# A change to a kernel

A Trainium2 kernel in Tile for eight cores. Each change is traced through the code before it is run; then its result is given, and at the end why.

## The inputs

From the reference program:

~~~python
kernel_name = 'mk_metaformer_d1_conv_nhwc256_r2_977fab'
~~~

The reference program's inputs, by name, type and shape, before any split over the cores:

~~~text
x: bfloat16 [4, 32, 32, 128]
L0_conv_w_offset: bfloat16 [3, 3, 128, 27]
L0_conv_b_offset: bfloat16 [27]
L0_conv_filt: bfloat16 [128, 128, 3, 3]
L0_ffn_gate_w: bfloat16 [128, 8]
L0_ffn_gate_b: bfloat16 [8]
L0_ffn_W1: bfloat16 [8, 128, 256]
L0_ffn_b1: bfloat16 [8, 256]
L0_ffn_W2: bfloat16 [8, 256, 128]
L0_ffn_b2: bfloat16 [8, 128]
~~~

## The kernel

This version passes the check below.

~~~python
import numpy as np
import concourse.bass as bass
from concourse import mybir
F32 = mybir.dt.float32
BF16 = mybir.dt.bfloat16
F16 = mybir.dt.float16
ALU = mybir.AluOpType
ACT = mybir.ActivationFunctionType
CORES = 8
TILES = 4
CHUNKS = 6
E = 8
def input_shard_spec():
    return {"x": (("core_a", "core_b"), None, None, None)}
def kernel(tc, ins, outs):
    nc = tc.nc
    out = outs[0]
    x = ins["x"].rearrange("b h w c -> (b h w) c")
    p = np.arange(128)
    a, w = p // 32, p % 32
    base = np.zeros((128, 27), np.float32)
    base[:, 0:9] = (a + 2)[:, None]
    base[:, 9:18] = w[:, None] + (np.arange(9) % 3)[None, :] - 1
    tie = np.tile(-1e-6 * np.arange(8, dtype=np.float32), (128, 1))
    const_np = np.concatenate(
        [
            np.eye(128, dtype=np.float32),
            base,
            np.tile(np.arange(32, dtype=np.float32), (128, 1)),
            tie,
            a[:, None],
            a[:, None] + 4,
            np.ones((128, 1)),
        ],
        axis=1,
    ).astype(np.float32)
    const_dram = nc.inline_tensor(np.ascontiguousarray(const_np), name="const_tab")
    flags_np = np.zeros((2, 128, 2), np.float32)
    flags_np[0, :, 0] = np.where(p < 64, 1e-6, 3e38)
    flags_np[1, :, 0] = np.where(p < 64, 3e38, 1e-6)
    flags_np[1, :, 1] = 16
    flags_dram = nc.inline_tensor(flags_np.reshape(256, 2), name="flag_tab")
    zeros_dram = nc.inline_tensor(np.zeros((1, 1024), np.float32), name="zero_tab")
    with (
        tc.sbuf_pool(name="cst", bufs=1) as cst,
        tc.sbuf_pool(name="wk", bufs=2) as wk,
        tc.sbuf_pool(name="big", bufs=1) as big,
        tc.psum_pool(name="pA", bufs=2) as pA,
        tc.psum_pool(name="pB", bufs=4) as pB,
        tc.psum_pool(name="pO", bufs=2) as pO,
    ):
        nc.scalar.preload_act_table(ACT.Gelu)
        xg = big.tile([128, 4, 2, 128], BF16, name="xg")
        nc.sync.dma_start(
            out=xg[:].rearrange("p g e c -> p g (e c)"), in_=x.rearrange("(g p e) c -> p g (e c)", p=128, e=2)
        )
        filt = cst.tile([128, 1152], BF16, name="filt")
        nc.sync.dma_start(out=filt[:], in_=ins["L0_conv_filt"].rearrange("f c i j -> f (c i j)"))
        half = nc.sync.partition_id() % 2
        vhalf = nc.vector.partition_id() % 2
        xl = big.tile([128, TILES, 128], BF16, name="xl")
        flags = cst.tile([128, 2], F32, name="flags")
        cf = cst.tile([128, 198], F32, name="cf")
        woff = cst.tile([128, 9, 27], BF16, name="woff")
        boff = cst.tile([128, 27], BF16, name="boff")
        gw = cst.tile([128, 8], BF16, name="gw")
        gbb = cst.tile([128, 8], BF16, name="gbb")
        gwb = cst.tile([128, 8], BF16, name="gwb")
        w1b = cst.tile([128, 8, 256], BF16, name="w1b")
        b2p = cst.tile([128, 128], BF16, name="b2p")
        w1 = cst.tile([128, 8, 256], BF16, name="w1")
        w2 = cst.tile([128, 8, 2, 128], BF16, name="w2")
        warm = cst.tile([128, 512], BF16, name="warm")
        nc.vector.memset(warm[:], 0.5)
        for i in range(10):
            pw = pB.tile([128, 512], F32, name="pw", tag="B")
            nc.tensor.matmul(pw[:], lhsT=warm[:, 0:128], rhs=warm[:], start=True, stop=True)
        def keep_warm(n):
            pw = pA.tile([128, 512], F32, name="pw2", tag="A")
            for _ in range(n):
                nc.tensor.matmul(pw[:], lhsT=warm[:, 0:128], rhs=warm[:], start=True, stop=True)
        nc.scalar.dma_start(out=cf[:], in_=const_dram[:, :])
        nc.sync.dma_start(out=flags[:], in_=flags_dram[bass.ds(half * 128, 128), :])
        nc.sync.dma_start(out=xl[:], in_=x[bass.ds(half * 512, 512), :].rearrange("(j p) c -> p j c", p=128))
        nc.scalar.dma_start(out=woff[:], in_=ins["L0_conv_w_offset"].rearrange("i j c o -> c (i j) o"))
        nc.scalar.dma_start(
            out=boff[:], in_=ins["L0_conv_b_offset"].rearrange("(a o) -> a o", a=1).broadcast_to([128, 27])
        )
        nc.sync.dma_start(out=w1[1:128], in_=ins["L0_ffn_W1"][:, 1:128, :].rearrange("e d h -> d e h"))
        nc.sync.dma_start(
            out=w1b[1:128],
            in_=ins["L0_ffn_W1"][:, 0:1, :].rearrange("e a h -> a e h").broadcast_to([127, 8, 256]),
        )
        nc.sync.dma_start(out=w1[0:1], in_=ins["L0_ffn_b1"].rearrange("(a e) h -> a e h", a=1))
        nc.sync.dma_start(
            out=w1b[0:1].rearrange("a e h -> a (e h)"), in_=zeros_dram[:, :].bitcast(BF16)
        )
        nc.sync.dma_start(out=gw[:], in_=ins["L0_ffn_gate_w"][:, :])
        nc.sync.dma_start(out=gwb[:], in_=ins["L0_ffn_gate_w"][0:1, :].broadcast_to([128, 8]))
        nc.sync.dma_start(
            out=gbb[:], in_=ins["L0_ffn_gate_b"].rearrange("(a o) -> a o", a=1).broadcast_to([128, 8])
        )
        nc.gpsimd.memset(b2p[:], 0.0)
        nc.sync.dma_start(out=b2p[0:8, :], in_=ins["L0_ffn_b2"][:, :])
        nc.sync.dma_start(out=w2[:], in_=ins["L0_ffn_W2"].rearrange("e (k h) d -> h e k d", k=2))
        ident = cst.tile([128, 128], F16, name="ident")
        identb = cst.tile([128, 128], BF16, name="identb")
        basec = cst.tile([128, 27], F32, name="basec")
        mhalf = cst.tile([128, 8], F32, name="mhalf")
        iota = cf[:, 155:187]
        lo_y, hi_y, ones = cf[:, 195:196], cf[:, 196:197], cf[:, 197:198]
        xT = [big.tile([128, CHUNKS * 128], F16, name=f"xT{i}") for i in range(3)]
        xTr = [v[:].rearrange("c (r w) -> c r w", w=32) for v in xT]
        EDGE = {0: slice(31, 32), 2: slice(0, 1)}
        Z = [[big.tile([128, 3, 128], F16, name=f"Z{ki}_{j}") for j in range(5)] for ki in range(3)]
        filtT = cst.tile([128, 9, 128], F16, name="filtT")
        SEQ = [1, 2, 0, 3]
        POS = {t: divmod(i, 2) for i, t in enumerate(SEQ)}
        offA = big.tile([128, TILES, 27], F32, name="offA")
        off = [offA[:, t] for t in range(TILES)]
        mkA = big.tile([128, TILES, 9], F32, name="mkA")
        okA = big.tile([128, TILES, 9], F32, name="okA")
        tres = [big.tile([128, 2, 128], F32, name=f"tres{q}") for q in range(2)]
        far = big.tile([128, TILES, 128], F16, name="far")
        xn2T = [big.tile([128, 2, 128], F16, name=f"xn2T{q}") for q in range(2)]
        xn2s = [big.tile([128, 128], F16, name=f"xn2_{t}") for t in range(TILES)]
        cwp = [big.tile([128, 2, 128], F16, name=f"cwp{q}") for q in range(2)]
        cw3 = big.tile([128, 8], F32, name="cw3")
        w1c = cst.tile([128, 8, 256], F16, name="w1c")
        gwc = cst.tile([128, 8], F16, name="gwc")
        gbt = cst.tile([128, 8], F32, name="gbt")
        nc.gpsimd.memset(mhalf[:], -0.5)
        for kj, col in EDGE.items():
            nc.gpsimd.memset(xTr[kj][:, :, col], 0.0)
        nc.gpsimd.tensor_copy(identb[:], cf[:, 0:128])
        def xgroup(g, e):
            return xg[:, bass.ds(vhalf * 2 + g if g < 2 else 2 - vhalf, 1), e, :].rearrange("p a c -> p (a c)")
        mv = [big.tile([128, 2, 2], F32, name=f"mv{g}") for g in range(3)]
        rs = [big.tile([128, 2], F32, name=f"rs{g}") for g in range(3)]
        xn = [big.tile([128, 2, 128], F16, name=f"xn{g}") for g in range(3)]
        pxs, sts = [None] * 3, [None] * 3
        def ln_stats(g):
            st = wk.tile([128, 2, 6], F32, name="st")
            for i in range(2):
                nc.vector.bn_stats(st[:, i, :], xgroup(g, i))
            sts[g] = st
        def ln_rstd(g):
            for i in range(2):
                nc.vector.bn_aggr(mv[g][:, i, :], sts[g][:, i, :])
            if g < 2:
                nc.vector.tensor_scalar_add(rs[g][:], mv[g][:, :, 1], 1e-6)
            else:
                nc.gpsimd.tensor_tensor(rs[g][:], mv[g][:, :, 1], flags[:, 0:1].to_broadcast([128, 2]), ALU.add)
            nc.gpsimd.tensor_tensor(rs[g][:], rs[g][:], mhalf[:, 0:2], ALU.pow)
        def ln_norm(g):
            for i in range(2):
                nc.vector.tensor_scalar(
                    xn[g][:, i, :], xgroup(g, i), mv[g][:, i, 0:1], rs[g][:, i : i + 1], ALU.subtract, ALU.mult
                )
        def ln_px(g):
            px = pB.tile([128, 2, 128], F16, name="px", tag="B")
            for i in range(2):
                nc.tensor.transpose(px[:, i, :], xn[g][:, i, :], ident[:])
            pxs[g] = px
        def ln_copy(g, copy):
            px = pxs[g]
            def put(kj, at, n, q):
                copy(
                    xT[kj][:, at : at + n].rearrange("c (q e) -> c e q", e=2), px[:, :, q : q + n // 2]
                )
            if g < 2:
                for kj in (0, 2, 1):
                    put(kj, 128 + 256 * g, 256, 0)
                    if kj != 1:
                        nc.gpsimd.memset(xTr[kj][:, 4 + 8 * g : 12 + 8 * g, EDGE[kj]], 0.0)
            else:
                for kj in (0, 2):
                    put(kj, 96, 32, 112)
                    put(kj, 640, 32, 0)
                    nc.gpsimd.memset(xTr[kj][:, 3:21:17, EDGE[kj]], 0.0)
                put(1, 0, 128, 64)
                put(1, 640, 128, 0)
        def filt_transposes():
            fv = filt[:].rearrange("f (c k) -> f k c", k=9)
            for g in range(3):
                pt = pB.tile([128, 3, 128], BF16, name="pt", tag="B")
                for k in range(3):
                    nc.tensor.transpose(pt[:, k, :], fv[:, 3 * g + k, :], identb[:])
                nc.scalar.copy(filtT[:, 3 * g : 3 * g + 3, :], pt[:])
        def make_off(ts):
            n = len(range(TILES)[ts])
            po = pO.tile([128, n, 27], F32, name="po", tag="O")
            for i, t in enumerate(range(TILES)[ts]):
                for k in range(9):
                    ki, kj = divmod(k, 3)
                    r = 4 * t + 3 + ki
                    nc.tensor.matmul(
                        po[:, i, :],
                        lhsT=xT[kj][:, 32 * r + kj - 1 : 32 * r + kj + 127],
                        rhs=woff[:, k, :],
                        start=(k == 0),
                        stop=(k == 8),
                    )
            nc.vector.tensor_tensor(
                offA[:, ts], po[:], basec[:].unsqueeze(1).to_broadcast([128, n, 27]), ALU.add
            )
            nc.scalar.activation(mkA[:, ts], offA[:, ts, 18:27], ACT.Tanh, scale=0.5)
        def near_mask(ts):
            nc.vector.tensor_scalar(okA[:, ts], offA[:, ts, 0:9], lo_y, None, ALU.is_ge)
            nc.vector.scalar_tensor_tensor(
                okA[:, ts], offA[:, ts, 0:9], hi_y, okA[:, ts], ALU.is_le, ALU.mult
            )
        def make_z(j, ki):
            pz = pB.tile([128, 3, 128], F32, name="pz", tag="B")
            r = 4 * j + 1 + ki
            nc.tensor.matmul(
                pz[:],
                lhsT=xT[1][:, 32 * r : 32 * r + 128],
                rhs=filtT[:, 3 * ki : 3 * ki + 3, :],
                start=True,
                stop=True,
            )
            nc.scalar.copy(Z[ki][j][:], pz[:])
        SLOT = {t: i % 2 for i, t in enumerate(SEQ)}
        dds = [big.tile([128, 9, 40], F32, name=f"dd{i}") for i in range(2)]
        das = [big.tile([128, 9, 40], F16, name=f"da{i}") for i in range(2)]
        mks = [big.tile([128, 2, 9], F16, name=f"mk{i}") for i in range(3)]
        MK = {1: mks[0][:, 0], 2: mks[1][:, 0], 0: mks[2][:, 0], 3: mks[2][:, 1]}
        hhs = [big.tile([128, 9, 40], F16, name=f"hh{i}") for i in range(2)]
        hys = [big.tile([128, 9, 8, 2], F16, name=f"hy{i}") for i in range(2)]
        def hat_dist(t, eng, ks=slice(0, 9)):
            dd, n = dds[SLOT[t]][:, ks], ks.stop - ks.start
            eng.tensor_tensor(
                dd[:, :, 0:32],
                off[t][:, 9:18][:, ks].unsqueeze(2).to_broadcast([128, n, 32]),
                iota.unsqueeze(1).to_broadcast([128, n, 32]),
                ALU.subtract,
            )
            eng.tensor_tensor(
                dd[:, :, 32:40],
                off[t][:, 0:9][:, ks].unsqueeze(2).to_broadcast([128, n, 8]),
                iota[:, 0:8].unsqueeze(1).to_broadcast([128, n, 8]),
                ALU.subtract,
            )
        def hat_abs(t, ks=slice(0, 9)):
            nc.scalar.activation(das[SLOT[t]][:, ks], dds[SLOT[t]][:, ks], ACT.Abs)
        def hat_mask(ts, m):
            n = len(range(TILES)[ts])
            nc.gpsimd.tensor_scalar(mkA[:, ts], mkA[:, ts], 0.5, 0.5, ALU.mult, ALU.add)
            nc.gpsimd.tensor_tensor(mks[m][:, 0:n], mkA[:, ts], okA[:, ts], ALU.mult)
        def hat_weights(t, ks=slice(0, 9)):
            hh, hy, n = hhs[SLOT[t]][:, ks], hys[SLOT[t]][:, ks], ks.stop - ks.start
            nc.vector.tensor_scalar(hh, das[SLOT[t]][:, ks], 1.0, -1.0, ALU.min, ALU.add)
            nc.vector.tensor_tensor(
                hy,
                hh[:, :, 32:40].unsqueeze(3).to_broadcast([128, n, 8, 2]),
                MK[t][:, ks].unsqueeze(2).unsqueeze(3).to_broadcast([128, n, 8, 2]),
                ALU.mult,
            )
        ENDS = slice(0, 4, 3)
        STEPS = [(t, ki) for t in SEQ for ki in range(3)]
        STs, pss, Ss, pcs = {}, {}, {}, {}
        def products(t, ki):
            hh, hy = hhs[SLOT[t]], hys[SLOT[t]]
            ST = wk.tile([128, 3, 8, 16, 2], F16, name="ST", bufs=4)
            ks = slice(3 * ki, 3 * ki + 3)
            nc.vector.tensor_tensor(
                ST[:],
                hy[:, ks].unsqueeze(3).to_broadcast([128, 3, 8, 16, 2]),
                hh[:, ks, 0:32]
                .rearrange("p k (a b) -> p k a b", b=2)
                .unsqueeze(2)
                .to_broadcast([128, 3, 8, 16, 2]),
                ALU.mult,
            )
            STs[t, ki] = ST
        def transposes(t, ki):
            ps = pB.tile([128, 3, 2, 128], F16, name="ps", tag="B")
            for kj in range(3):
                for ch in range(2):
                    nc.tensor.transpose(
                        ps[:, kj, ch, :],
                        STs[t, ki][:, kj, 4 * ch : 4 * ch + 4].rearrange("p a b c -> p (a b c)"),
                        ident[:],
                    )
            s = wk.tile([128, 3, 2, 128], F16, name="S", bufs=4)
            if ki < 2:
                nc.scalar.copy(s[:], ps[:])
            else:
                nc.vector.tensor_copy(s[:], ps[:])
            Ss[t, ki] = s
        def gather(t, ki):
            if ki == 0:
                pcs[t] = pO.tile([128, 128], F32, name="pc", tag="O")
                nc.tensor.matmul(pcs[t][:], lhsT=identb[:], rhs=xl[:, t, :], start=True, stop=False)
            for kj in range(3):
                for ch in range(2):
                    nc.tensor.matmul(
                        pcs[t][:],
                        lhsT=Ss[t, ki][:, kj, ch, :],
                        rhs=Z[ki][t + ch][:, kj, :],
                        start=False,
                        stop=False,
                    )
        ln2 = {}
        def residual(t):
            q, i = POS[t]
            pc = pcs[t]
            nc.tensor.matmul(pc[:], lhsT=ident[:], rhs=far[:, t, :], start=False, stop=True)
            nc.scalar.copy(tres[q][:, i, :], pc[:])
        def ln2_stats(t):
            st2 = wk.tile([128, 6], F32, name="st2")
            mv2 = wk.tile([128, 2], F32, name="mv2")
            nc.vector.bn_stats(st2[:], tres[POS[t][0]][:, POS[t][1], :])
            nc.vector.bn_aggr(mv2[:], st2[:])
            rs2 = wk.tile([128, 1], F32, name="rs2")
            nc.vector.tensor_scalar_add(rs2[:], mv2[:, 1:2], 1e-5)
            nc.gpsimd.tensor_tensor(rs2[:], rs2[:], mhalf[:, 0:1], ALU.pow)
            ln2[t] = (mv2, rs2)
        def ln2_norm(t):
            mv2, rs2 = ln2[t]
            q, i = POS[t]
            tc.keep_in_program_order(
                nc.vector.tensor_scalar(
                    xn2s[t][:, 1:128], tres[q][:, i, 1:128], mv2[:, 0:1], rs2[:], ALU.subtract, ALU.mult
                )
            )
        def ln2_transpose(t):
            q, i = POS[t]
            pt2 = pA.tile([128, 128], F16, name="pt2", tag="A")
            tc.keep_in_program_order(nc.tensor.transpose(pt2[:], xn2s[t][:], ident[:]))
            nc.scalar.copy(xn2T[q][:, i, :], pt2[:])
        lgs, m8s, ths, cwTs, paccs = {}, {}, {}, {}, {}
        def gate_a(t):
            q, i = POS[t]
            pg = pA.tile([128, 8], F32, name="pg", tag="A")
            tc.keep_in_program_order(
                nc.tensor.matmul(pg[:], lhsT=xn2T[q][:, i, :], rhs=gwc[:], start=True, stop=True)
            )
            lg = wk.tile([128, 8], F32, name="lg")
            m8 = wk.tile([128, 8], F32, name="m8")
            z = wk.tile([128, 8], F32, name="z")
            th = wk.tile([128, 8], F32, name="th")
            nc.vector.tensor_tensor(lg[:], pg[:], gbt[:], ALU.add)
            nc.vector.max(m8[:], lg[:])
            nc.vector.tensor_scalar(z[:], lg[:], m8[:, 0:1], None, ALU.subtract)
            nc.scalar.activation(th[:], z[:], ACT.Tanh, scale=0.5)
            lgs[t], m8s[t], ths[t] = lg, m8, th
        def gate_b(t):
            q, i = POS[t]
            lg, m8, th = lgs[t], m8s[t], ths[t]
            den = wk.tile([128, 8], F32, name="den")
            ex = wk.tile([128, 8], F32, name="ex")
            sm = wk.tile([128, 1], F32, name="sm")
            sel = wk.tile([128, 8], F32, name="sel")
            nc.vector.tensor_scalar(den[:], th[:], -1.0, 1.0, ALU.mult, ALU.add)
            nc.vector.reciprocal(den[:], den[:])
            nc.vector.scalar_tensor_tensor(ex[:], th[:], 1.0, den[:], ALU.add, ALU.mult, accum_out=sm[:])
            nc.vector.scalar_tensor_tensor(sel[:], lg[:], m8[:, 1:2], ex[:], ALU.is_ge, ALU.mult)
            nc.vector.reciprocal(sm[:], sm[:])
            nc.vector.tensor_scalar_mul(cwp[q][:, i, 0:8], sel[:], sm[:])
            if t == SEQ[-1]:
                nc.vector.tensor_scalar_mul(cw3[:], sel[:], sm[:])
        def expert_bias(t):
            q, i = POS[t]
            pct = pA.tile([128, 128], F16, name="pct", tag="A")
            nc.tensor.transpose(pct[:], cwp[q][:, i, :], ident[:])
            cwTs[t] = wk.tile([128, 128], F16, name="cwT", bufs=4)
            nc.scalar.copy(cwTs[t][:], pct[:])
        hs, mines = {}, {}
        def ffn_up(t, g):
            ph = pB.tile([128, 2, 2, 128], F32, name="ph", tag="B")
            for j in range(2):
                for kc in range(2):
                    nc.tensor.matmul(
                        ph[:, j, kc, :],
                        lhsT=w1c[:, 2 * g + j, 128 * kc : 128 * kc + 128],
                        rhs=xn2T[POS[t][0]][:, POS[t][1], :],
                        start=True,
                        stop=True,
                    )
            h = wk.tile([128, 2, 2, 128], BF16, name="h", bufs=8)
            nc.scalar.activation(h[:], ph[:], ACT.Gelu)
            hs[t, g] = h
        def ffn_down(t, gs):
            n = 2 * len(gs)
            py = pB.tile([128, n, 128], F32, name="py", tag="B")
            for j in range(n):
                h = hs[t, gs[j // 2]]
                for kc in range(2):
                    nc.tensor.matmul(
                        py[:, j, :],
                        lhsT=h[:, j % 2, kc, :],
                        rhs=w2[:, 2 * gs[0] + j, kc, :],
                        start=(kc == 0),
                        stop=(kc == 1),
                    )
            q, i = POS[t]
            ys = wk.tile([128, n, 128], F16, name="ys", bufs=3)
            nc.vector.tensor_tensor(
                ys[:], py[:], cwp[q][:, i, 2 * gs[0] : 2 * gs[0] + n].unsqueeze(2).to_broadcast([128, n, 128]), ALU.mult
            )
            return ys
        def ffn_bias(t):
            nc.tensor.matmul(paccs[t][:], lhsT=cwTs[t][:], rhs=b2p[:], start=False, stop=False)
        def ffn_acc(t, ys, n, last):
            if last is False:
                paccs[t] = pO.tile([128, 128], F32, name="pacc", tag="O")
            for j in range(n):
                nc.tensor.matmul(
                    paccs[t][:], lhsT=ident[:], rhs=ys[:, j, :], start=(j == 0 and last is False), stop=(last is True and j == n - 1)
                )
        def ffn_out(t):
            q, i = POS[t]
            mines[t] = big.tile([128, 128], BF16, name=f"mine{t}")
            return nc.vector.tensor_add(mines[t][:], paccs[t][:], tres[q][:, i, :])
        def ffn_last(t):
            q, i = POS[t]
            mines[t] = big.tile([128, 128], BF16, name=f"mine{t}")
            py = pB.tile([128, 2, 128], F32, name="pyl", tag="B")
            ys = wk.tile([128, 2, 128], F16, name="ysl")
            for j in range(2):
                for kc in range(2):
                    nc.tensor.matmul(
                        py[:, j, :], lhsT=hs[t, 3][:, j, kc, :], rhs=w2[:, 6 + j, kc, :], start=(kc == 0), stop=(kc == 1)
                    )
            for j in range(2):
                nc.scalar.mul(ys[:, j, :], py[:, j, :], cw3[:, 6 + j : 7 + j])
            return ys
        ov = out.rearrange("b h w c -> (b h w) c").rearrange("(r t p) c -> p t r c", r=8, t=TILES, p=128)
        def far_samples():
            bad = big.tile([128, TILES, 9], F32, name="bad")
            nc.vector.tensor_mul(bad[:], mkA[:], okA[:])
            nc.vector.tensor_sub(bad[:], mkA[:], bad[:])
            ya = big.tile([128, TILES, 9], F32, name="ya")
            for t in range(TILES):
                for ki in range(3):
                    nc.vector.tensor_scalar(
                        ya[:, t, 3 * ki : 3 * ki + 3],
                        off[t][:, 3 * ki : 3 * ki + 3],
                        flags[:, 1:2],
                        float(ki - 3 + 4 * t),
                        ALU.add,
                        ALU.add,
                    )
            hxa = big.tile([128, TILES, 9, 32], F16, name="hxa")
            for t in range(TILES):
                dx = wk.tile([128, 9, 32], F32, name="dx")
                nc.vector.tensor_tensor(
                    dx[:],
                    off[t][:, 9:18].unsqueeze(2).to_broadcast([128, 9, 32]),
                    iota.unsqueeze(1).to_broadcast([128, 9, 32]),
                    ALU.subtract,
                )
                nc.scalar.activation(dx[:], dx[:], ACT.Abs)
                nc.vector.tensor_scalar(hxa[:, t], dx[:], 1.0, -1.0, ALU.min, ALU.add)
            facc = big.tile([128, TILES, 128], F32, name="facc")
            nc.vector.memset(facc[:], 0.0)
            with tc.For_i(0, 8) as c:
                xc = wk.tile([128, 128], BF16, name="xc")
                nc.sync.dma_start(out=xc[:], in_=x[bass.ds(c * 128, 128), :])
                stc = wk.tile([128, 6], F32, name="stc")
                mvc = wk.tile([128, 2], F32, name="mvc")
                nc.vector.bn_stats(stc[:], xc[:])
                nc.vector.bn_aggr(mvc[:], stc[:])
                rsc = wk.tile([128, 1], F32, name="rsc")
                nc.vector.tensor_scalar_add(rsc[:], mvc[:, 1:2], 1e-6)
                nc.gpsimd.tensor_tensor(rsc[:], rsc[:], mhalf[:, 0:1], ALU.pow)
                nmc = wk.tile([128, 1], F32, name="nmc")
                nc.vector.scalar_tensor_tensor(nmc[:], mvc[:, 0:1], -1.0, rsc[:], ALU.mult, ALU.mult)
                xnc = wk.tile([128, 128], F16, name="xnc")
                nc.vector.tensor_scalar(xnc[:], xc[:], rsc[:], nmc[:], ALU.mult, ALU.add)
                pxc = pA.tile([128, 128], F16, name="pxc", tag="A")
                nc.tensor.transpose(pxc[:], xnc[:], ident[:])
                xcT = wk.tile([128, 128], F16, name="xcT")
                nc.vector.tensor_copy(xcT[:], pxc[:])
                zc = wk.tile([128, 9, 128], F16, name="zc")
                for ki in range(3):
                    pz = pA.tile([128, 3, 128], F32, name="pzc", tag="A")
                    nc.tensor.matmul(
                        pz[:], lhsT=xcT[:], rhs=filtT[:, 3 * ki : 3 * ki + 3, :], start=True, stop=True
                    )
                    nc.scalar.copy(zc[:, 3 * ki : 3 * ki + 3, :], pz[:])
                for t in range(TILES):
                    dy = wk.tile([128, 9, 4], F32, name="dy")
                    nc.vector.tensor_tensor(
                        dy[:],
                        ya[:, t].unsqueeze(2).to_broadcast([128, 9, 4]),
                        iota[:, 0:4].unsqueeze(1).to_broadcast([128, 9, 4]),
                        ALU.subtract,
                    )
                    nc.scalar.activation(dy[:], dy[:], ACT.Abs)
                    nc.vector.tensor_scalar(dy[:], dy[:], 1.0, -1.0, ALU.min, ALU.add)
                    hyc = wk.tile([128, 9, 4], F16, name="hyc")
                    nc.vector.tensor_tensor(
                        hyc[:], dy[:], bad[:, t].unsqueeze(2).to_broadcast([128, 9, 4]), ALU.mult
                    )
                    sf = wk.tile([128, 9, 128], F16, name="sf")
                    for ki in range(3):
                        ks = slice(3 * ki, 3 * ki + 3)
                        SF = wk.tile([128, 3, 4, 32], F16, name="SF")
                        nc.vector.tensor_tensor(
                            SF[:],
                            hyc[:, ks].unsqueeze(3).to_broadcast([128, 3, 4, 32]),
                            hxa[:, t, ks].unsqueeze(2).to_broadcast([128, 3, 4, 32]),
                            ALU.mult,
                        )
                        psf = pA.tile([128, 3, 128], F16, name="psf", tag="A")
                        for kj in range(3):
                            nc.tensor.transpose(
                                psf[:, kj, :], SF[:, kj].rearrange("p a b -> p (a b)"), ident[:]
                            )
                        nc.scalar.copy(sf[:, ks], psf[:])
                    pf = pA.tile([128, 128], F32, name="pf", tag="A")
                    for k in range(9):
                        nc.tensor.matmul(
                            pf[:], lhsT=sf[:, k, :], rhs=zc[:, k, :], start=(k == 0), stop=(k == 8)
                        )
                    nc.vector.tensor_add(facc[:, t, :], facc[:, t, :], pf[:])
                nc.vector.tensor_scalar_add(ya[:], ya[:], -4.0)
            nc.vector.tensor_copy(far[:], facc[:])
        def ffn_consts():
            tc.keep_in_program_order(nc.gpsimd.tensor_tensor(gbt[:], cf[:, 187:195], gbb[:], ALU.add))
            tc.keep_in_program_order(nc.gpsimd.tensor_tensor(gwc[:], gw[:], gwb[:], ALU.subtract))
            for t in range(TILES):
                nc.gpsimd.memset(xn2s[t][:, 0:1], 1.0)
            for q in range(2):
                nc.gpsimd.memset(cwp[q][:], 0.0)
        def make_w1c(e, eng):
            tc.keep_in_program_order(
                eng.tensor_tensor(w1c[:, e, :], w1[:, e, :], w1b[:, e, :], ALU.subtract)
            )
        cnt = cst.tile([128, 1], F32, name="cnt")
        near = cst.tile([1, 1], mybir.dt.int32, name="near")
        def count_near():
            pn = pA.tile([1, 1], F32, name="pn", tag="A")
            nc.tensor.matmul(pn[:], lhsT=cnt[:], rhs=ones, start=True, stop=True)
            nc.vector.tensor_copy(near[:], pn[:])
        def step(g):
            t, ki = STEPS[g]
            if g + 1 < len(STEPS):
                products(*STEPS[g + 1])
            transposes(t, ki)
            if g == 1:
                ln_px(2)
            if g:
                gather(*STEPS[g - 1])
            if g == 1:
                ln_copy(2, nc.vector.tensor_copy)
                hat_weights(2)
                make_off(ENDS)
                hat_dist(0, nc.gpsimd)
                hat_dist(3, nc.gpsimd)
            for zj, zk in {
                0: [(1, 2), (2, 2)],
                1: [(3, 0)],
                2: [(3, 1)],
                3: [(3, 2)],
                4: [(0, 0)],
                5: [(0, 1)],
                6: [(0, 2)],
                7: [(4, 0)],
                8: [(4, 1)],
                9: [(4, 2)],
            }.get(g, []):
                make_z(zj, zk)
            if g == 0:
                ln_norm(2)
                hat_abs(2)
                for e in range(2):
                    make_w1c(e, nc.gpsimd)
            elif g == 2:
                near_mask(ENDS)
                nc.vector.reduce_sum(cnt[:], okA[:].rearrange("p t k -> p (t k)"), axis=mybir.AxisListType.X)
                hat_mask(ENDS, 2)
                hat_abs(0)
                nc.gpsimd.memset(far[:], 0.0)
                for e in range(2, 8):
                    make_w1c(e, nc.gpsimd)
            elif g == 3:
                count_near()
                hat_weights(0)
            elif g == 4:
                hat_abs(3)
            elif g == 5:
                hat_weights(3)
                residual(1)
                ln2_stats(1)
                ffn_consts()
            elif g == 6:
                residual(2)
                ln2_stats(2)
            elif g == 7:
                ln2_norm(1)
            elif g == 8:
                ln2_transpose(1)
                ln2_norm(2)
            elif g == 9:
                residual(0)
                ln2_stats(0)
                gate_a(1)
                ln2_transpose(2)
            elif g == 10:
                gate_b(1)
                gate_a(2)
                ffn_up(1, 0)
            elif g == 11:
                ln2_norm(0)
                ffn_up(1, 1)
                gate_b(2)
        ENG = mybir.EngineType
        early = tc.manual_schedule(engines={ENG.DVE, ENG.Activation, ENG.Pool, ENG.PE})
        early.__enter__()
        ln_stats(0)
        ln_rstd(0)
        ln_stats(1)
        nc.vector.tensor_copy(ident[:], cf[:, 0:128])
        ln_rstd(1)
        nc.gpsimd.tensor_tensor(basec[:], cf[:, 128:155], boff[:], ALU.add)
        ln_norm(0)
        ln_px(0)
        ln_copy(0, nc.scalar.copy)
        ln_stats(2)
        ln_norm(1)
        ln_px(1)
        filt_transposes()
        ln_rstd(2)
        ln_copy(1, nc.vector.tensor_copy)
        make_off(slice(1, 2))
        hat_dist(1, nc.vector, slice(0, 3))
        near_mask(slice(1, 2))
        hat_mask(slice(1, 2), 0)
        hat_abs(1, slice(0, 3))
        make_z(1, 0)
        hat_dist(1, nc.vector, slice(3, 9))
        make_off(slice(2, 3))
        hat_abs(1, slice(3, 9))
        hat_dist(2, nc.gpsimd)
        make_z(2, 0)
        make_z(1, 1)
        make_z(2, 1)
        keep_warm(6)
        hat_weights(1, slice(0, 3))
        products(1, 0)
        hat_weights(1, slice(3, 9))
        near_mask(slice(2, 3))
        hat_mask(slice(2, 3), 1)
        IF_STEP = 5
        for g in range(12):
            if g == IF_STEP:
                early.__exit__(None, None, None)
                inside = nc.values_load(near[:], min_val=0, max_val=128 * 9 * TILES)
                with tc.If(inside < 128 * 9 * TILES):
                    far_samples()
            step(g)
        gather(*STEPS[11])
        residual(3)
        ln2_stats(3)
        ffn_up(1, 2)
        ln2_transpose(0)
        gate_a(0)
        ffn_up(1, 3)
        ln2_norm(3)
        gate_b(0)
        ln2_transpose(3)
        gate_a(3)
        gate_b(3)
        everys = {t: big.tile([128, CORES, 128], BF16, name=f"every{t}") for t in SEQ}
        with tc.collective(
            replica_groups=[list(range(8))], shared_outs=[everys[t][:] for t in SEQ], sems=TILES
        ) as cc:
            incs = {}
            def receive(k):
                t = SEQ[k]
                cc.wait_inc(cc.sems[k], incs[t], acquire=[everys[t][:]])
                store = nc.sync.dma_start(out=ov[:, t], in_=everys[t][:])
                if k == 2:
                    tc.add_manual_dep(
                        store.ins,
                        last_mine.ins.name,
                        mybir.DependencyInfo(mybir.DependencyClass.Sync, mybir.DependencyReason.DATA),
                        reason="last broadcast first",
                    )
            def share(k):
                t = SEQ[k]
                incs[t] = cc.remote_dma_broadcast_einops(
                    everys[t][:], mines[t][:], remote_sem=cc.sems[k], repeat="R p f -> S p R f"
                )
            for k, t in enumerate(SEQ):
                up = SEQ[k + 1] if k < 3 else None
                ys = ffn_down(t, [0, 1])
                if up is not None:
                    ffn_up(up, 0)
                    ffn_up(up, 1)
                ffn_acc(t, ys, 4, False)
                expert_bias(t)
                ffn_bias(t)
                ys = ffn_down(t, [2, 3] if k < 3 else [2])
                if up is not None:
                    ffn_up(up, 2)
                    ffn_up(up, 3)
                if k == 3:
                    ysl = ffn_last(t)
                    ffn_acc(t, ys, 2, None)
                    ys = ysl
                ffn_acc(t, ys, 4 if k < 3 else 2, True)
                last_mine = ffn_out(t)
                if k:
                    receive(k - 1)
                share(k)
            receive(3)
~~~

## The check

Each version is built for the chip and then run in the instruction-level simulator with its race detector on. The run must end, and the outputs must be finite and agree with the reference within bounds. A version can fail by a data race, a semaphore race, a deadlock, NaN or inf, wrong values, a read of memory that it has not written, or a refusal by the build. The simulator fills memory that was never written with NaN and refuses most reads of bytes that still belong to an earlier tile. Tile gives a tile its slot at its first write; tiles of one tag take their slots in the order in which the code first writes them, while other ready work may be reordered; a deadlock over slots is found when the kernel is built.

## Change 1, to the kernel above

~~~diff
--- before.py
+++ after.py
@@ -242,8 +242,11 @@
                 iota[:, 0:8].unsqueeze(1).to_broadcast([128, n, 8]),
                 ALU.subtract,
             )
-        def hat_abs(t, ks=slice(0, 9)):
-            nc.scalar.activation(das[SLOT[t]][:, ks], dds[SLOT[t]][:, ks], ACT.Abs)
+        def hat_abs(t, ks=slice(0, 9), pool=True):
+            if pool:
+                nc.gpsimd.tensor_scalar(das[SLOT[t]][:, ks], dds[SLOT[t]][:, ks], 0.0, 1.0, ALU.abs_max, ALU.min)
+            else:
+                nc.scalar.activation(das[SLOT[t]][:, ks], dds[SLOT[t]][:, ks], ACT.Abs)
         def hat_mask(ts, m):
             n = len(range(TILES)[ts])
             nc.gpsimd.tensor_scalar(mkA[:, ts], mkA[:, ts], 0.5, 0.5, ALU.mult, ALU.add)
@@ -550,7 +553,7 @@
                 hat_weights(2)
                 make_off(ENDS)
                 hat_dist(0, nc.gpsimd)
-                hat_dist(3, nc.gpsimd)
+                hat_abs(0)
             for zj, zk in {
                 0: [(1, 2), (2, 2)],
                 1: [(3, 0)],
@@ -566,22 +569,20 @@
                 make_z(zj, zk)
             if g == 0:
                 ln_norm(2)
-                hat_abs(2)
                 for e in range(2):
                     make_w1c(e, nc.gpsimd)
             elif g == 2:
                 near_mask(ENDS)
                 nc.vector.reduce_sum(cnt[:], okA[:].rearrange("p t k -> p (t k)"), axis=mybir.AxisListType.X)
                 hat_mask(ENDS, 2)
-                hat_abs(0)
+                hat_dist(3, nc.gpsimd)
+                hat_abs(3)
                 nc.gpsimd.memset(far[:], 0.0)
                 for e in range(2, 8):
                     make_w1c(e, nc.gpsimd)
             elif g == 3:
                 count_near()
                 hat_weights(0)
-            elif g == 4:
-                hat_abs(3)
             elif g == 5:
                 hat_weights(3)
                 residual(1)
@@ -630,11 +631,11 @@
         hat_dist(1, nc.vector, slice(0, 3))
         near_mask(slice(1, 2))
         hat_mask(slice(1, 2), 0)
-        hat_abs(1, slice(0, 3))
+        hat_abs(1, slice(0, 3), False)
         make_z(1, 0)
         hat_dist(1, nc.vector, slice(3, 9))
         make_off(slice(2, 3))
-        hat_abs(1, slice(3, 9))
+        hat_abs(1, slice(3, 9), False)
         hat_dist(2, nc.gpsimd)
         make_z(2, 0)
         make_z(1, 1)
@@ -645,6 +646,7 @@
         hat_weights(1, slice(3, 9))
         near_mask(slice(2, 3))
         hat_mask(slice(2, 3), 1)
+        hat_abs(2)
         IF_STEP = 5
         for g in range(12):
             if g == IF_STEP:
~~~

### Trace

1. Hunks in order.
 - `hat_abs` gains `pool=True`. The default branch is `nc.gpsimd.tensor_scalar(das.., dds.., 0.0, 1.0, ALU.abs_max, ALU.min)`; the other branch keeps the ScalarE `ACT.Abs`. It touches `dds[0..1]` (F32) and `das[0..1]` (F16).
 - Step 1: `hat_dist(3, nc.gpsimd)` becomes `hat_abs(0)`.
 - Step 0 loses `hat_abs(2)`. Step 2 swaps `hat_abs(0)` for `hat_dist(3)` plus `hat_abs(3)`. Step 4 loses `hat_abs(3)`.
 - The two early calls for tile 1 pass `False`.
 - `hat_abs(2)` now stands after `hat_mask(slice(2, 3), 1)`, before the loop.
 No pool, tag, tile or PSUM allocation changes.

2. Values of the new form. The old result was `da = |d|`, then `tensor_scalar(hh, da, 1.0, -1.0, ALU.min, ALU.add)`, giving min(|d|,1)-1. The new result is max(|d|,|0|) = |d|, clamped to 1, rounded to F16.
 For d = -0.3: |d| = 0.3, the min keeps 0.3, F16 rounds it, and the weight is about -0.7, as before. For d = 17: the old da is 17 and is clamped to 1 later; the new da is 1, and the later min leaves it. Both give 0.
 Rounding is monotone and 1.0 is exact in F16, so clamping before the rounding equals clamping after it. Swapped scalars would be a fault, but `hat_mask` uses the same positional form (`0.5, 0.5, ALU.mult, ALU.add`), and 0.0 pairs with `abs_max`, 1.0 with `min`. The arithmetic is unchanged.

3. Is the operand legal on GpSimd? Input and output are SBUF tiles from `big`; nothing is in PSUM, which the Trainium skill forbids to this engine. Shapes are [128, 9, 40] on both sides, with immediates for scalars. F32 in and F16 out is an elementwise cast on write; no accumulator takes part, so a low-precision accumulation check has no subject.
 The one open item is the operator `abs_max` on this engine. The Trainium skill does not say which ALU operators GpSimd takes; the kernel runs `ALU.pow`, `mult`, `add` and `subtract` there. This stays a residual risk of a build refusal, with nothing printed that shows one.

4. Slot reuse. `SEQ = [1, 2, 0, 3]` gives SLOT 1→0, 2→1, 0→0, 3→1. Tiles 1 and 0 share index 0; tiles 2 and 3 share index 1. Moving calls can clobber a buffer in program order, which tracked dependencies would then faithfully preserve as wrong values.
 Index 0, `dds`: written by `hat_dist(1, ..0:3)` and `(3:9)`, read by the two ScalarE `hat_abs(1)` calls before the loop, written by `hat_dist(0)` at step 1, read by `hat_abs(0)` directly after. Sound.
 Index 0, `das`: written by `hat_abs(1)`, read by `hat_weights(1, 0:3)` and `(3:9)` before the loop, written at step 1, read by `hat_weights(0)` at step 3. The next writer would be a further tile of slot 0; none exists. Sound.

5. Index 1. `dds[1]`: `hat_dist(2, nc.gpsimd)` before the loop, then `hat_abs(2)` at the end of the prologue, then `hat_dist(3)` at step 2. Had `hat_dist(3)` come before the read, tile 2 would be lost; it comes two steps after.
 `das[1]`: written by `hat_abs(2)` before the loop, read by `hat_weights(2)` at step 1, overwritten by `hat_abs(3)` at step 2, read by `hat_weights(3)` at step 5. Is the earlier overwrite (step 2 instead of 4) ahead of any reader of tile 2? `hat_weights` is the only reader of `das`, and `products` reads `hhs` and `hys`. The sole tile 2 read is at step 1. That closes it.

6. `hhs` and `hys`: their writers remain at steps 1, 3 and 5. Products run one ahead: `products(1,2)` at step 1, `products(2,0)` at step 2, `products(2,2)` at step 4, `products(0,0)` at step 5, `products(3,0)` at step 8. Weights for tile 0 at step 3 follow the last tile 1 product at step 1; weights for tile 3 at step 5 follow `products(2,2)` at step 4. Nothing moved here.

7. First-write order of sources. `hat_dist(0)` at step 1 stands after `make_off(ENDS)`, which writes `offA` for tiles 0 and 3. `hat_dist(3)` at step 2 reads `off[3]`, written by that same call. `hat_abs(2)` reads `dds[1]`, all 40 columns filled by the two writes in `hat_dist` (0:32 and 32:40). No unwritten bytes.

8. Order on one engine. `early` lists DVE, Activation, Pool and PE, so these queues follow the text until step 5. Could Pool block a queue that Pool itself waits on?
 Pool last before the loop: `hat_dist(2)`, `hat_mask(slice(2, 3), 1)`, `hat_abs(2)`. The mask waits for `near_mask` on DVE and for the tanh from `make_off(slice(2, 3))` on ScalarE, both earlier in the text.
 Step 0: `make_w1c` 0 and 1 wait on DMAs of `w1` and `w1b`, issued at the top.
 Step 1: memsets in `ln_copy(2)`, then `hat_dist(0)` and `hat_abs(0)`. DVE at step 1 runs `hat_weights(2)` before the `make_off(ENDS)` add; it needs `hat_abs(2)`, which lies ahead of all of step 1 on Pool. Had that call remained after `hat_dist(0)`, DVE and Pool would wait on each other; it does not.
 Step 2: `hat_mask(ENDS, 2)` waits for DVE `near_mask` and the step 1 tanh; then `hat_dist(3)`, `hat_abs(3)`, the `far` memset and `make_w1c` 2 to 7. `hat_abs(3)` waits for DVE `hat_weights(2)`, earlier in the text.
 Every wait points backward in the text, so no cycle closes.

9. Same-engine reads on Pool. `hat_dist(0)` writes `dds[0]` and `hat_abs(0)` reads it next. The Trainium skill warns that consecutive Pool instructions are no barrier between Q7 cores where one core reads another's partitions. Here all operands span the same 128 partitions, core k keeps its 16, and Tile records the read after write in any case. Across engines, Pool to DVE on `das` is a plain tracked dependency on named tiles.

10. Removed ScalarE work. Three `Abs` activations leave that queue. Nothing else took a result from them besides `das`, and the semaphores are generated. `far_samples` keeps its own `Abs` on `dx`, untouched. The `far` memset still precedes the `tc.If` at step 5. Slots of PSUM tags A, B, O keep their order of first writes.

11. Weighing. The riskiest new access is the write of `das[1]` by `hat_abs(3)` at step 2; `hat_weights(2)` at step 1 closes it as the only earlier reader. The queue risk of Pool against DVE is closed by `hat_abs(2)` standing before the loop. What remains is only the acceptance of `abs_max` on GpSimd, which no printed line contradicts. The forecast is a pass.

Verdict before the run: it passes the check (chance of passing: 83 in 100).

### Result

The version was refused by the build.

~~~text
AssertionError: tensor_scalar on nc.gpsimd: op0=abs_max and op1=min must each be one of bypass, add, subtract, mult, max, min, is_equal, is_gt, is_ge, is_le, is_lt, the Pool engine's TENSOR_SCALAR op set (neuron-cc: NCC_IXCG966 "Instruction engine check failed (Pool)"; a bit-vector op pair is a Vector-engine-only form there, NCC_IBIR766). not_equal and the bit-vector ops run on nc.vector.tensor_scalar; divide, pow, mod and abs_max on neither engine's tensor_scalar
~~~

## Trying a fix

The message refuses op0=abs_max in a tensor_scalar on nc.gpsimd; op1=min is in its list. It also rules out nc.vector.tensor_scalar for abs_max. The only such call is the new default branch of hat_abs, reached by hat_abs(2), hat_abs(0) and hat_abs(3). Step 3 of the trace left this operator open; kernel lines with ALU.pow on Pool are tensor_tensor calls and prove nothing for tensor_scalar. The other Pool tensor_scalar, in hat_mask, uses mult and add, both listed. A repair can form |d| on Pool from accepted operators: -2*min(d, 0) by tensor_scalar with min and mult, then d plus that by tensor_tensor. The clamp at 1 can go, since hat_weights applies it. Returning the three calls to ScalarE would undo the change.

~~~diff
--- before.py
+++ after.py
@@ -245,5 +245,7 @@
         def hat_abs(t, ks=slice(0, 9), pool=True):
             if pool:
-                nc.gpsimd.tensor_scalar(das[SLOT[t]][:, ks], dds[SLOT[t]][:, ks], 0.0, 1.0, ALU.abs_max, ALU.min)
+                neg = wk.tile([128, ks.stop - ks.start, 40], F32, name="neg")
+                nc.gpsimd.tensor_scalar(neg[:], dds[SLOT[t]][:, ks], 0.0, -2.0, ALU.min, ALU.mult)
+                nc.gpsimd.tensor_tensor(das[SLOT[t]][:, ks], dds[SLOT[t]][:, ks], neg[:], ALU.add)
             else:
                 nc.scalar.activation(das[SLOT[t]][:, ks], dds[SLOT[t]][:, ks], ACT.Abs)
~~~

For d = -0.3 the scratch holds 0.6 and the sum is 0.3; for d = 17 it holds zero and the sum is 17. Only the final write rounds to F16, as before. Both operators are listed, and Pool already runs F32 tensor_tensor with an F16 result in hat_mask. Two scratch slots add 2,880 bytes per partition, small against the space left. Their users all run in order on Pool, so no new wait cycle appears. A pass is likely. Chance of passing: 90 in 100.

The patched version passed the check.

The run confirms that replacing the `abs_max` line suffices for this check, though the patched version was not run on a chip. The patch cures the fault. All three moved calls stay on Pool with their new places. It gives up the single fused instruction and the early clamp at 1, and adds a scratch tile. The clamp in `hat_weights` still bounds the distances.

## Why change 1 failed

The operator set belongs to the instruction and the engine together, and the build's message states it: both operators of a Pool `tensor_scalar` are checked, so an accepted second operator does not save the line. Before the change each absolute value was an `ACT.Abs` activation on ScalarE, to which that set does not apply.

On a chip. The build refuses this version, so no program exists and nothing reaches a chip.

The trace in hindsight. Step 3 went wrong. It named the right line and the right question, then offered as comfort that the kernel runs `ALU.pow`, `mult`, `add` and `subtract` on that engine, and step 11 turned the open item into a pass.

The message excludes `pow` from `tensor_scalar` too. The kernel keeps an exponent tile, `mhalf`, for its `tensor_tensor` calls with `ALU.pow`, and before the change every absolute value in it went through `ACT.Abs`. These were hints that the operator set differs by instruction, though the full list was not printed before the run.

Step 2 leaned on `hat_mask` for the positional form, which fits, but that says nothing about operators.

Step 8 also gives a false counterfactual. `hat_abs(2)` stood in step 0, ahead of `hat_dist(0)` in step 1, so it could not have "remained" after it. A call placed there would come after its reader `hat_weights(2)`, which would then read `das[1]` unwritten; the two queues would not wait on each other.

The failing build never reached the slot and queue questions of steps 4 to 8. The patched version keeps the moved calls where the change put them, and it passed, which bears out the conclusion of those steps that the new order is sound.

To carry over. When a change moves an elementwise operation to Pool, check each ALU operator against the set for that exact instruction; an operator seen in Pool's `tensor_tensor` does not show that Pool's `tensor_scalar` takes it.
